# Re-slotting the two-section software pipeline of a fused PixArt block, with matching reorders in the sync and GpSimd streams

A Trainium2 kernel in raw Bass, reviewed for correctness before it was run.

## The reference

~~~python
import numpy as np
import jax
import jax.numpy as jnp
def _softmax(x, axis=-1):
    return jax.nn.softmax(x, axis=axis)
def _gelu(x):
    return jax.nn.gelu(x, approximate=True)
def _silu(x):
    return jax.nn.silu(x)
def _sigmoid(x):
    return jax.nn.sigmoid(x)
def _layernorm(x, axis=-1, eps=1e-05):
    m = jnp.mean(x, axis=axis, keepdims=True)
    v = jnp.var(x, axis=axis, keepdims=True)
    return (x - m) / jnp.sqrt(v + eps)
def _scatter_add(tgt, idx, src, axis=0):
    return tgt.at[idx].add(src)
def _segment_sum(src, seg, n):
    return jax.ops.segment_sum(src, seg, n)
kernel_name = 'mk_pixart_seq_d1_seqx_r4_5fe24f'
def setup_inputs(seed: int=0):
    np.random.seed(seed)
    _w = jnp.asarray
    def _rec_inputs():
        import jax
        import jax.numpy as jnp
        _rk = jax.random.key(seed)
        x = -0.0002928 + 1 * jax.random.normal(jax.random.fold_in(_rk, 1), (16, 256, 256), jnp.float32)
        _lenS = 256 - jax.random.randint(jax.random.fold_in(_rk, 7), (16,), 0, max(1, 256 // 4) + 1, jnp.int32)
        _lenS2 = 256 - jax.random.randint(jax.random.fold_in(_rk, 8), (16,), 0, max(1, 256 // 4) + 1, jnp.int32)
        cond_1024 = 0.0061147 + 1.02565 * jax.random.normal(jax.random.fold_in(_rk, 11), (16, 256), jnp.float32)
        _ctx_1024P = jax.random.normal(jax.random.fold_in(_rk, 12), (16, 16, 256), jnp.float32)
        _ctx_1024c = jax.random.dirichlet(jax.random.fold_in(_rk, 512), 0.3 * jnp.ones((16,), jnp.float32), (16, 256))
        _ctx_1024t = jnp.einsum('bsk,bkd->bsd', _ctx_1024c, _ctx_1024P)
        _ctx_1024t = _ctx_1024t * jax.lax.rsqrt(jnp.mean(jnp.square(_ctx_1024t)) + 1e-12) * 0.953939
        ctx_1024 = -0.00265004 + 0.998804 * (_ctx_1024t + 0.3 * jax.random.normal(jax.random.fold_in(_rk, 612), (16, 256, 256), jnp.float32))
        return (x, cond_1024, ctx_1024)
    x, cond_1024, ctx_1024 = _rec_inputs()
    def _L0_xcond_setup():
        import jax, jax.numpy as jnp
        import numpy as np
        LN_EPS = 1e-06
        def _ln(x):
            mu = jnp.mean(x, axis=-1, keepdims=True)
            var = jnp.var(x, axis=-1, keepdims=True)
            return (x - mu) * jax.lax.rsqrt(var + LN_EPS)
        key = jax.random.key(seed)
        H, NH = (256, 16)
        B, N, S = (4, 256, 77)
        MLP = int(H * 4.0)
        ks = jax.random.split(key, 20)
        s = 1.0 / np.sqrt(H)
        return {'x': jax.random.normal(ks[0], (B, N, H), jnp.float32), 'c': jax.random.normal(ks[1], (B, H), jnp.float32), 'context': jax.random.normal(ks[2], (B, S, H), jnp.float32), 'W_mod': jax.random.normal(ks[3], (H, 6 * H), jnp.float32) * s, 'b_mod': jnp.zeros((6 * H,), jnp.float32), 'W_qkv': jax.random.normal(ks[4], (H, 3 * H), jnp.float32) * s, 'b_qkv': jnp.zeros((3 * H,), jnp.float32), 'W_proj': jax.random.normal(ks[5], (H, H), jnp.float32) * s, 'b_proj': jnp.zeros((H,), jnp.float32), 'W_qc': jax.random.normal(ks[6], (H, H), jnp.float32) * s, 'b_qc': jnp.zeros((H,), jnp.float32), 'W_kvc': jax.random.normal(ks[7], (H, 2 * H), jnp.float32) * s, 'b_kvc': jnp.zeros((2 * H,), jnp.float32), 'W_cproj': jax.random.normal(ks[8], (H, H), jnp.float32) * s, 'b_cproj': jnp.zeros((H,), jnp.float32), 'W_mlp1': jax.random.normal(ks[9], (H, MLP), jnp.float32) * s, 'b_mlp1': jnp.zeros((MLP,), jnp.float32), 'W_mlp2': jax.random.normal(ks[10], (MLP, H), jnp.float32) * (1.0 / np.sqrt(MLP)), 'b_mlp2': jnp.zeros((H,), jnp.float32)}
    _L0_xcond_all = _L0_xcond_setup()
    _L0_xcond_in = {k: v for k, v in _L0_xcond_all.items() if k in ('W_mod', 'b_mod', 'W_qkv', 'b_qkv', 'W_proj', 'b_proj', 'W_qc', 'b_qc', 'W_kvc', 'b_kvc', 'W_cproj', 'b_cproj', 'W_mlp1', 'b_mlp1', 'W_mlp2', 'b_mlp2')}
    del _L0_xcond_all
    return {'x': x, 'cond_1024': cond_1024, 'ctx_1024': ctx_1024, 'L0_xcond_W_mod': _L0_xcond_in['W_mod'], 'L0_xcond_b_mod': _L0_xcond_in['b_mod'], 'L0_xcond_W_qkv': _L0_xcond_in['W_qkv'], 'L0_xcond_b_qkv': _L0_xcond_in['b_qkv'], 'L0_xcond_W_proj': _L0_xcond_in['W_proj'], 'L0_xcond_b_proj': _L0_xcond_in['b_proj'], 'L0_xcond_W_qc': _L0_xcond_in['W_qc'], 'L0_xcond_b_qc': _L0_xcond_in['b_qc'], 'L0_xcond_W_kvc': _L0_xcond_in['W_kvc'], 'L0_xcond_b_kvc': _L0_xcond_in['b_kvc'], 'L0_xcond_W_cproj': _L0_xcond_in['W_cproj'], 'L0_xcond_b_cproj': _L0_xcond_in['b_cproj'], 'L0_xcond_W_mlp1': _L0_xcond_in['W_mlp1'], 'L0_xcond_b_mlp1': _L0_xcond_in['b_mlp1'], 'L0_xcond_W_mlp2': _L0_xcond_in['W_mlp2'], 'L0_xcond_b_mlp2': _L0_xcond_in['b_mlp2']}
def reference(x, cond_1024, ctx_1024, L0_xcond_W_mod, L0_xcond_b_mod, L0_xcond_W_qkv, L0_xcond_b_qkv, L0_xcond_W_proj, L0_xcond_b_proj, L0_xcond_W_qc, L0_xcond_b_qc, L0_xcond_W_kvc, L0_xcond_b_kvc, L0_xcond_W_cproj, L0_xcond_b_cproj, L0_xcond_W_mlp1, L0_xcond_b_mlp1, L0_xcond_W_mlp2, L0_xcond_b_mlp2):
    import jax
    import jax.numpy as jnp
    def _L0_xcond_ref(x, c, context, W_mod, b_mod, W_qkv, b_qkv, W_proj, b_proj, W_qc, b_qc, W_kvc, b_kvc, W_cproj, b_cproj, W_mlp1, b_mlp1, W_mlp2, b_mlp2):
        import jax, jax.numpy as jnp
        import numpy as np
        LN_EPS = 1e-06
        def _ln(x):
            mu = jnp.mean(x, axis=-1, keepdims=True)
            var = jnp.var(x, axis=-1, keepdims=True)
            return (x - mu) * jax.lax.rsqrt(var + LN_EPS)
        B, N, H = x.shape
        NH = 16
        hd = H // NH
        scale = hd ** (-0.5)
        c_proj = jax.nn.silu(c) @ W_mod + b_mod
        shift_a, scale_a, gate_a, shift_m, scale_m, gate_m = jnp.split(c_proj, 6, axis=-1)
        def modulate(t, shift, sc):
            return t * (1 + sc[:, None]) + shift[:, None]
        x_norm = modulate(_ln(x), shift_a, scale_a)
        qkv = x_norm @ W_qkv + b_qkv
        q, k, v = jnp.split(qkv, 3, axis=-1)
        q = q.reshape(B, N, NH, hd).transpose(0, 2, 1, 3)
        k = k.reshape(B, N, NH, hd).transpose(0, 2, 1, 3)
        v = v.reshape(B, N, NH, hd).transpose(0, 2, 1, 3)
        attn_w = jax.nn.softmax(jnp.einsum('bhqd,bhkd->bhqk', q, k) * scale, axis=-1)
        attn_out = jnp.einsum('bhqk,bhkd->bhqd', attn_w, v)
        attn_out = attn_out.transpose(0, 2, 1, 3).reshape(B, N, H)
        attn_out = attn_out @ W_proj + b_proj
        x = x + gate_a[:, None] * attn_out
        S = context.shape[1]
        q_c = _ln(x) @ W_qc + b_qc
        kv_c = _ln(context) @ W_kvc + b_kvc
        k_c, v_c = jnp.split(kv_c, 2, axis=-1)
        q_c = q_c.reshape(B, N, NH, hd).transpose(0, 2, 1, 3)
        k_c = k_c.reshape(B, S, NH, hd).transpose(0, 2, 1, 3)
        v_c = v_c.reshape(B, S, NH, hd).transpose(0, 2, 1, 3)
        c_attn_w = jax.nn.softmax(jnp.einsum('bhqd,bhsd->bhqs', q_c, k_c) * scale, axis=-1)
        c_attn_out = jnp.einsum('bhqs,bhsd->bhqd', c_attn_w, v_c)
        c_attn_out = c_attn_out.transpose(0, 2, 1, 3).reshape(B, N, H)
        c_attn_out = c_attn_out @ W_cproj + b_cproj
        x = x + c_attn_out
        x_norm2 = modulate(_ln(x), shift_m, scale_m)
        h = jax.nn.gelu(x_norm2 @ W_mlp1 + b_mlp1)
        h = h @ W_mlp2 + b_mlp2
        x = x + gate_m[:, None] * h
        return x
    x = _L0_xcond_ref(x, cond_1024, ctx_1024, L0_xcond_W_mod, L0_xcond_b_mod, L0_xcond_W_qkv, L0_xcond_b_qkv, L0_xcond_W_proj, L0_xcond_b_proj, L0_xcond_W_qc, L0_xcond_b_qc, L0_xcond_W_kvc, L0_xcond_b_kvc, L0_xcond_W_cproj, L0_xcond_b_cproj, L0_xcond_W_mlp1, L0_xcond_b_mlp1, L0_xcond_W_mlp2, L0_xcond_b_mlp2)
    return x
_drawn_inputs = setup_inputs
def setup_inputs(seed=0):
    import zlib
    import numpy as np
    out = dict(_drawn_inputs(seed))
    spreads = {'L0_xcond_b_mod': (0.0, 0.1),
     'L0_xcond_b_qkv': (0.0, 0.1),
     'L0_xcond_b_proj': (0.0, 0.1),
     'L0_xcond_b_qc': (0.0, 0.571),
     'L0_xcond_b_kvc': (0.0, 0.1),
     'L0_xcond_b_cproj': (0.0, 0.1),
     'L0_xcond_b_mlp1': (0.0, 0.1),
     'L0_xcond_b_mlp2': (0.0, 0.1)}
    factors = {}
    for name, (base, spread) in spreads.items():
        noise = np.random.default_rng([zlib.crc32(name.encode()), seed]).standard_normal(out[name].shape)
        drawn = base * np.exp(spread * noise) if base else spread * noise
        out[name] = jnp.asarray(drawn.astype(out[name].dtype))
    for name, factor in factors.items():
        out[name] = (out[name] * factor).astype(out[name].dtype)
    return out
~~~

## The kernel before

This version passed the check below.

Parts that the change does not touch are left out, as marked.

~~~python
import concourse.bass as bass
from concourse import mybir
from contextlib import ExitStack
fp32 = mybir.dt.float32
f32r = mybir.dt.float32r
ALU = mybir.AluOpType
ACT = mybir.ActivationFunctionType
AXIS = mybir.AxisListType
B, N, H, NH, MLP = 16, 256, 256, 16, 1024
HD = H // NH
CB = H // 128
NB = N // 128
FB = MLP // 128
PAIRS = NH // 2
EPS = 1e-6
SCALE = HD ** -0.5
HI, LO = 0, 1
PLAN = {
    "A": [("scan_x", 0, 0, 0), ("attend_y", -2, 0, 0),
          ("split_y1", -2, 0, 0),
          ("stats_c", -1, 0, 0),
          ("up0", -3, 0, 1), ("up1", -3, 0, 1),
          ("pv_x3", -1, 1, 1),
          ("max_y1", -2, 2, 2),
          ("norm_x1", -1, 2, 2),
          ("apply_c", -1, 3, 3),
          ("out_x", -1, 4, 4),
          ("stats_y", -1, 5, 5),
          ("T_c", -1, 5, 6),
          ("pv_y0", -2, 5, 6), ("up2", -3, 6, 7), ("up3", -3, 6, 7), ("apply_y", -1, 7, 7),
          ("split_x0", 0, 8, 8),
          ("k_y", -1, 8, 9), ("T_y", -1, 8, 9),
          ("pv_y1", -2, 9, 9), ("max_x0", 0, 9, 10),
          ("q_y", -1, 10, 11), ("v_x", 0, 12, 12),
          ("norm_y0", -2, 12, 13), ("pv_y2", -2, 13, 13)],
    "B": [("scan_y", -1, 0, 0), ("attend_x", 0, 0, 0),
          ("split_x1", 0, 0, 0),
          ("stats_x", 1, 0, 0),
          ("down0", -3, 0, 1),
          ("pv_y3", -2, 1, 1),
          ("max_x1", 0, 2, 2),
          ("norm_y1", -2, 2, 2), ("apply_x", 1, 3, 3),
          ("out_y", -2, 4, 4),
          ("stats_m", -2, 5, 5), ("pv_x0", 0, 5, 5),
          ("T_x", 1, 6, 6), ("apply_m", -2, 7, 7),
          ("k_x", 1, 8, 8), ("split_y0", -1, 8, 8),
          ("q_x", 1, 9, 9), ("T_m", -2, 9, 10),
          ("pv_x1", 0, 9, 9), ("max_y0", -1, 10, 11),
          ("v_y", -1, 11, 12),
          ("norm_x0", 0, 12, 13), ("pv_x2", 0, 13, 13), ("down1", -3, 14, 15)],
}
STAGES = [(name, shift) for section in "AB" for name, shift, _, _ in PLAN[section]]
RANK = {name: i for i, (name, _) in enumerate(STAGES)}
SHIFT = dict(STAGES)
FIRST, LAST = -1, B + 2
LOOP = (4, B - 1)
UPS = [f"up{u}" for u in range(FB // 2)]
ACT_USES = {n: 1 for n in ("T_y", "T_c", "q_y", "k_y", "T_x", "T_m", "q_x", "k_x", *UPS)}
BANK_USES = ACT_USES | {n: 1 for n in ("out_x", "max_x0", "max_x1", "v_x", "out_y", "max_y0", "max_y1", "v_y",
                                       "down0", "down1")}
SCANS = {"scan_x": NH, "scan_y": NH}
ATTENDS = {"attend_x": NH, "attend_y": NH}
GROUPS = {f"pv_{s}{g}": 1 for s in "xy" for g in range(4)}
HALVES = {f"norm_{s}{h}": 1 for s in "xy" for h in range(2)}
NORMS = {"stats_c": 1, "stats_y": 1, "stats_m": 1, "stats_x": 1}
LOADS = {"x": {"q_x": 12}, "y": {"q_y": 12}}
MAXIMA = {"split_x0": 1, "split_x1": 1, "split_y0": 1, "split_y1": 1}
ROWS = [{"max_x0": 2, "max_y0": 2}, {"max_x1": 2, "max_y1": 2}]
LINKS = {n: 1 for n in ("stats_c", "stats_y", "stats_x", "stats_m", "T_x", "T_m", *MAXIMA)}
def build(nc, x, cond, ctx_in, W_mod, b_mod, W_qkv, b_qkv, W_proj, b_proj, W_qc, b_qc, W_kvc, b_kvc,
          W_cproj, b_cproj, W_mlp1, b_mlp1, W_mlp2, b_mlp2, out):
    def before(per, t, stage):
        def at(step, clamp):
            total = 0
            for name, n in per.items():
                ran = step + SHIFT[name] + (1 if RANK[name] < RANK[stage] else 0)
                total += n * (min(max(ran, 0), B) if clamp else ran)
            return total
        if isinstance(t, int):
            return at(t, True)
        slope = at(1, False) - at(0, False)
        base = at(0, False)
        return t * slope + base if slope else base
    def bank_of(t, stage, use):
        return (before(BANK_USES, t if isinstance(t, int) else LOOP[0], stage) + use) % 2
    def wait(eng, sem, value):
        if not isinstance(value, int) or value > 0:
            eng.wait_ge(sem, value)
    def head_of(half, g, j):
        return (2 * (2 * half + g) + j // 2) + PAIRS * (j % 2)
    es = ExitStack()
    with es:
        def sb(name, shape, dt=fp32):
            return es.enter_context(nc.sbuf_tensor(name, shape, dt))
        def sem(name):
            return es.enter_context(nc.semaphore(name))
        def dram(name, shape, dt=fp32):
            return nc.dram_tensor(name, shape, dt, kind="Internal").ap()
        WT = sb("WT", [128, 2, 4 * 2048], f32r)
        def weight(start, blocks, cols):
            return [WT[:, part, start:start + blocks * cols].rearrange("p (c n) -> p c n", c=blocks)
                    for part in (HI, LO)]
        w_qkv = weight(0, CB, 3 * H)
        w_qc = weight(1536, CB, H)
        w_kvc = weight(2048, CB, 2 * H)
        w_proj = weight(3072, 2, H)
        w_cproj = weight(3584, 2, H)
        w_mlp1 = weight(4096, CB, MLP)
        w_mlp2 = weight(6144, FB, H)
        QS = {s: sb(f"QS_{s}", [128, PAIRS, N], f32r) for s in "xy"}
        KS = {s: sb(f"KS_{s}", [128, PAIRS, N], f32r) for s in "xy"}
        V = {s: sb(f"V_{s}", [128, NB, NH, 32]) for s in "xy"}
        P = sb("P", [128, 8, NB, N])
        SQ = sb("SQ", [128, 2, 2, N], f32r)
        SK = sb("SK", [128, 2, 2, N], f32r)
        xT_x = sb("xT_x", [128, 2, CB, N], f32r)
        xT_y = sb("xT_y", [128, 2, CB, N], f32r)
        xT_c = sb("xT_c", [128, 2, CB, N], f32r)
        xT_m = sb("xT_m", [128, 2, CB, N], f32r)
        HH = sb("HH", [128, 2, FB, N], f32r)
        HF = sb("HF", [128, 2, 2, N])
        xn_a = sb("xn_a", [128, NB, H])
        xn_b = sb("xn_b", [128, NB, H])
        x_in = sb("x_in", [128, NB, H])
        c_in = sb("c_in", [128, NB, H])
        x1 = sb("x1", [128, NB, H])
        x1_bias = sb("x1_bias", [128, NB, H])
        x2 = sb("x2", [128, NB, H])
        x2_bias = sb("x2_bias", [128, NB, H])
        x_bias = sb("x_bias", [128, NB, H])
        y = sb("y", [128, NB, H])
        xm = sb("xm", [128, CB, N])
        gated = xm
        PT = sb("PT", [128, 2, 8, 32])
        PN = sb("PN", [128, 8, 2, HD])
        PO = sb("PO", [128, N])
        OT = sb("OT", [128, 2, 2, N], f32r)
        rsum = sb("rsum", [128, 2, 8])
        MX = sb("MX", [128, NB, 2, 2, PAIRS // 2])
        MH = sb("MH", [128, 2, NB, 2, 2, PAIRS // 2], f32r)
        MT = [sb(f"MT{i}", [NH, N], f32r) for i in range(2)]
        stats = sb("stats", [128, 4, 6])
        mv = sb("mv", [128, 4, 2])
        rstd = sb("rstd", [128, 4])
        var_eps = sb("var_eps", [128, 4])
        minus_half = sb("minus_half", [128, 4])
        eps = sb("eps", [128, 4])
        spare = sb("spare", [128, 1])
        ident = sb("ident", [128, 128])
        bias_cols = sb("bias_cols", [128, 64])
        bc_v = {"x": sb("bc_v_x", [128, H]), "y": sb("bc_v_y", [128, H])}
        bc_proj = sb("bc_proj", [128, H])
        bc_cproj = sb("bc_cproj", [128, H])
        bc_mlp2 = sb("bc_mlp2", [128, H])
        gb_a = sb("gb_a", [128, H])
        gb_m = sb("gb_m", [128, H])
        gate_a = sb("gate_a", [128, H])
        gate_m = sb("gate_m", [128, H])
        mod_x = sb("mod_x", [128, 4])
# ... lines 160 to 169 left out
        scan_bank = [es.enter_context(nc.psum_tensor(f"scan{i}", [128, 512], fp32)) for i in range(2)]
        score_bank = [es.enter_context(nc.psum_tensor(f"score{i}", [128, 512], fp32)) for i in range(2)]
        pv_bank = [es.enter_context(nc.psum_tensor(f"pv{i}", [128, 512], fp32)) for i in range(2)]
        bank = [es.enter_context(nc.psum_tensor(f"bank{i}", [128, 512], fp32)) for i in range(2)]
# ... lines 174 to 232 left out
                return [turned(0, 2 * H), plain(2 * H, 3 * H), turned(3 * H, 5 * H), plain(5 * H, 6 * H),
                        turned(6 * H, 8 * H)]
            if i == 1:
                return [turned(0, H), plain(H, 2 * H), turned(2 * H, 3 * H), plain(3 * H, 8 * H)]
            return [plain(0, 2048)]
        block = es.enter_context(nc.Block())
        def steps(eng, step):
            for t in range(FIRST, LOOP[0]):
                yield_step(step, t)
            with eng.Fori(LOOP[0], LOOP[1]) as t:
                step(t, lambda name: True)
            for t in range(LOOP[1], LAST + 1):
                yield_step(step, t)
        def yield_step(step, t):
            step(t, lambda name: 0 <= t + SHIFT[name] < B)
        def section(letter, t, has, slot, tasks, column=2):
            for s in range(NH):
                slot(s)
                for stage in PLAN[letter]:
                    name = stage[0]
                    if stage[column] == s and name in tasks and has(name):
                        tasks[name](t)
        MODC, QKVC, QCC, KVCC, MLPC = 0, 12, 18, 20, 24
        PARTS = ((HI, HI), (HI, LO), (LO, HI))
        @block.sync
        def _(sp):
            sp.dma_start(cond_sb[:, 0, :], cond).then_inc(s_small, 16)
            for start, src in ((MODC, b_mod), (QKVC, b_qkv), (QCC, b_qc), (KVCC, b_kvc), (MLPC, b_mlp1)):
                rows = src.rearrange("(k p) -> k p", p=128)
                sp.dma_start(bias_rows[start:start + rows.shape[0], :], rows).then_inc(s_small, 16)
            for i in range(2):
                sp.dma_start(gate_bias[:, i * H:(i + 1) * H],
                             b_mod[(3 * i + 2) * H:(3 * i + 3) * H].partition_broadcast(B)).then_inc(s_small, 16)
            stage_w = P[:, :, :, :].rearrange("p a b c -> p (a b c)")
            sp.dma_start(stage_w[:, 0:CB * 6 * H].rearrange("p (c n) -> p c n", c=CB),
                         W_mod.rearrange("(c p) n -> p c n", p=128)).then_inc(s_wmod, 16)
            for dst, src in ((bc_v["x"], b_qkv[2 * H:3 * H]), (bc_v["y"], b_kvc[H:2 * H]), (bc_proj, b_proj),
                             (bc_cproj, b_cproj), (bc_mlp2, b_mlp2)):
                sp.dma_start(dst[:, :], src.partition_broadcast(128)).then_inc(s_const, 16)
            def load_weights(i):
                if i < 2:
                    sp.wait_ge(s_mod, 2)
                else:
                    sp.wait_ge(s_weight_lo, i - 1)
                to = stage_w[:, (i % 2) * 2048:(i % 2 + 1) * 2048]
                if i == 0:
                    sp.dma_start(to[:, 0:1536].rearrange("p (c n) -> p c n", c=CB),
                                 W_qkv.rearrange("(c p) n -> p c n", p=128)).then_inc(s_weight[i], 16)
                    sp.dma_start(to[:, 1536:2048].rearrange("p (c n) -> p c n", c=CB),
                                 W_qc.rearrange("(c p) n -> p c n", p=128)).then_inc(s_weight[i], 16)
                elif i == 1:
                    sp.dma_start(to[:, 0:1024].rearrange("p (c n) -> p c n", c=CB),
                                 W_kvc.rearrange("(c p) n -> p c n", p=128)).then_inc(s_weight[i], 16)
                    for k, w in enumerate((W_proj, W_cproj)):
                        dst = to[:, 1024 + 512 * k:1536 + 512 * k].rearrange("p (c n) -> p c n", c=2)
                        for g in range(2):
                            for j in range(4):
                                row = 32 * j + HD * g
                                for half in range(2):
                                    head = head_of(half, g, j)
                                    sp.dma_start(dst[row:row + HD, half, :],
                                                 w[head * HD:(head + 1) * HD, :]).then_inc(s_weight[i], 16)
                elif i == 2:
                    sp.dma_start(to.rearrange("p (c n) -> p c n", c=CB),
                                 W_mlp1.rearrange("(c p) n -> p c n", p=128)).then_inc(s_weight[i], 16)
                else:
                    sp.dma_start(to.rearrange("p (c n) -> p c n", c=FB),
                                 W_mlp2.rearrange("(c p) n -> p c n", p=128)).then_inc(s_weight[i], 16)
            sp.wait_ge(s_modC, 1)
            sp.dma_start(d_mod.rearrange("b p k -> p b k"), mod_all[:, :, :]).then_inc(s_modD, 16)
            load_weights(0)
            sp.wait_ge(s_modC, 2)
            sp.dma_start(d_gate, gate_all).then_inc(s_modD, 16)
            sp.wait_ge(s_modD, 32)
            def stack(t, s, which, half):
                src, dst, parts = {"q": (SQ, QS[s], (HI, HI, LO)), "k": (SK, KS[s], (HI, LO, HI))}[which]
                if half == 0:
                    sp.wait_ge(s_bank_done, before(BANK_USES, t, f"{which}_{s}") + 1)
                for par in range(2):
                    for c, part in enumerate(parts):
                        row = 64 * par + HD * c
                        sp.dma_start(dst[row:row + HD, 4 * half:4 * half + 4, :].bitcast(fp32),
                                     src[64 * half:64 * half + 64, part, par, :].bitcast(fp32))\
                            .then_inc(s_load[s][half], 16)
            def second_halves(t, s, attend, has):
                wait(sp, s_score_full, before(ATTENDS, t, attend) + (NH if has(attend) else 0))
                stack(t, s, "k", 1)
                stack(t, s, "q", 1)
            def rows(t, s, half):
                sp.wait_ge(s_bank_done, before(BANK_USES, t, f"max_{s}{half}") + 1)
                for par in range(2):
                    row = 64 * par + 3 * HD
                    sp.dma_start(QS[s][row:row + 2, 4 * half:4 * half + 4, :].bitcast(fp32),
                                 MT[half][8 * par:8 * par + 8, :].bitcast(fp32)).then_inc(s_row[half], 16)
            def step(t, has):
                if has("down0"):
                    wait(sp, s_y, (t - 3) * 2)
                    sp.dma_start(gate_m[:, :], d_gate[t - 3, H:2 * H].partition_broadcast(128)).then_inc(s_gate_m, 16)
                if has("max_y1"):
                    rows(t, "y", 1)
                if has("T_m"):
                    sp.dma_start(mod_m[:, :], d_mod[t - 2, :, 4:8]).then_inc(s_modm, 16)
                if has("scan_x"):
                    wait(sp, s_x1, t)
                    sp.dma_start(gate_a[:, :], d_gate[t, 0:H].partition_broadcast(128)).then_inc(s_gate_a, 16)
                if has("scan_x"):
                    wait(sp, s_xn_c, t)
                    sp.dma_start(c_in[:, :, :], ctx_in[t].rearrange("(a p) c -> p a c", p=128)).then_inc(s_c, 16)
                if has("k_y"):
                    stack(t, "y", "k", 0)
                if has("max_x0"):
                    rows(t, "x", 0)
                if has("q_y"):
                    stack(t, "y", "q", 0)
                if has("stats_x"):
                    wait(sp, s_x_bias, t + 1)
                    sp.dma_start(x_in[:, :, :], x[t + 1].rearrange("(a p) c -> p a c", p=128)).then_inc(s_x, 16)
                    sp.dma_start(mod_x[:, :], d_mod[t + 1, :, 0:4]).then_inc(s_modx, 16)
                if isinstance(t, int) and t == FIRST:
                    load_weights(1)
                    load_weights(2)
                if has("q_y"):
                    second_halves(t, "y", "attend_y", has)
                if isinstance(t, int) and t == 0:
                    load_weights(3)
                if has("max_x1"):
                    rows(t, "x", 1)
                if has("k_x"):
                    stack(t, "x", "k", 0)
                    stack(t, "x", "q", 0)
                if has("max_y0"):
                    rows(t, "y", 0)
                if has("q_x"):
                    second_halves(t, "x", "attend_x", has)
                if has("down1"):
                    sp.wait_ge(s_y, (t - 3) * 2 + 2)
                    sp.dma_start(out[t - 3].rearrange("(a p) c -> p a c", p=128), y[:, :, :]).then_inc(s_out, 16)
            steps(sp, step)
            sp.wait_ge(s_out, 16 * B)
        @block.gpsimd
        def _(pool):
            nc.gpsimd.memset(ident[:, :], 0.0).then_inc(s_pool, 1)
            pool.wait_ge(s_pool, 1)
            nc.gpsimd.affine_select(out=ident[:, :], in_=ident[:, :], compare_op=ALU.not_equal, fill=1.0, base=0,
                                    pattern=[[-1, 128]], channel_multiplier=1).then_inc(s_ident, 1)
            nc.gpsimd.memset(V["x"][:, :, :, :], 1.0)
            nc.gpsimd.memset(V["y"][:, :, :, :], 1.0).then_inc(s_ident, 1)
            nc.gpsimd.memset(KS["x"][:, :, :].bitcast(fp32), 1.0)
            nc.gpsimd.memset(KS["y"][:, :, :].bitcast(fp32), 1.0).then_inc(s_ident, 1)
            nc.gpsimd.memset(eps[:, :], EPS)
            nc.gpsimd.memset(minus_half[:, :], -0.5).then_inc(s_ident, 1)
            pool.wait_ge(s_ident, 4)
            pool.wait_ge(s_const, 16 * 5)
            def deviation(t, stage, n):
                pool.wait_ge(s_mv, before(NORMS, t, stage) + 1)
                nc.gpsimd.tensor_tensor(var_eps[:, 0:n], mv[:, 0:n, 1], eps[:, 0:n], ALU.add).then_inc(s_eps, 1)
                pool.wait_ge(s_eps, before(NORMS, t, stage) + 1)
                nc.gpsimd.tensor_tensor(rstd[:, 0:n], var_eps[:, 0:n], minus_half[:, 0:n], ALU.pow).then_inc(s_rstd, 1)
            def hidden_low(t, u):
                pool.wait_ge(s_bank_done, before(BANK_USES, t, f"up{u}") + 1)
                nc.gpsimd.tensor_tensor(HH[:, LO, 2 * u:2 * u + 2, :], HF[:, u % 2, :, :],
                                        HH[:, HI, 2 * u:2 * u + 2, :].bitcast(fp32),
                                        ALU.subtract).then_inc(s_hidden_lo, 1)
            def step(t, has):
                if has("stats_c"):
                    deviation(t, "stats_c", 2)
                if has("up0"):
                    hidden_low(t, 0)
                    hidden_low(t, 1)
                if has("stats_y"):
                    deviation(t, "stats_y", 2)
                if has("up0"):
                    hidden_low(t, 2)
                    hidden_low(t, 3)
                if has("scan_x"):
                    pool.wait_ge(s_gate_a, t * 16 + 16)
                    nc.gpsimd.tensor_tensor(gb_a[:, :], gate_a[:, :], bc_proj[:, :], ALU.mult).then_inc(s_gb_a, 1)
                    pool.wait_ge(s_x, t * 16 + 16)
                    pool.wait_ge(s_gb_a, t + 1)
                    for a in range(NB):
                        last = nc.gpsimd.tensor_tensor(x_bias[:, a, :], x_in[:, a, :], gb_a[:, :], ALU.add)
                    last.then_inc(s_x_bias, 1)
                if has("up0"):
                    pool.wait_ge(s_gate_m, (t - 3) * 16 + 16)
                    nc.gpsimd.tensor_tensor(gb_m[:, :], gate_m[:, :], bc_mlp2[:, :], ALU.mult).then_inc(s_gb_m, 1)
                    pool.wait_ge(s_gb_m, t - 2)
                    for a in range(NB):
                        last = nc.gpsimd.tensor_tensor(x2_bias[:, a, :], x2[:, a, :], gb_m[:, :], ALU.add)
                    last.then_inc(s_x2_bias, 1)
                if has("stats_x"):
                    deviation(t, "stats_x", 2)
                if has("stats_m"):
                    deviation(t, "stats_m", 2)
                if has("stats_y"):
                    for a in range(NB):
                        last = nc.gpsimd.tensor_tensor(x1_bias[:, a, :], x1[:, a, :], bc_cproj[:, :], ALU.add)
                    last.then_inc(s_x1_bias, 1)
            steps(pool, step)
        @block.tensor
        def _(pe):
            pe.wait_ge(s_ident, 3)
            pe.wait_ge(s_small, 16 * 8)
            pe.wait_ge(s_bias_rows, 1)
            nc.tensor.transpose(scan_bank[0][:, 0:32], bias_rows, ident[0:32, 0:32])
            nc.tensor.transpose(scan_bank[0][:, 32:64], turned_rows, ident[0:32, 0:32])
            pe.wait_ge(s_silu, 1)
            for c in range(CB):
                last = nc.tensor.transpose(scan_bank[1][:, c * B:(c + 1) * B],
                                           cond_sb[:, 2, c * 128:(c + 1) * 128], ident[0:B, 0:B])
            last.then_inc(s_startT, 1)
            pe.wait_ge(s_startC, 1)
            pe.wait_ge(s_wmod, 16)
            wmod = P[:, :, :, :].rearrange("p a b c -> p (a b c)")[:, 0:CB * 6 * H].rearrange("p (c n) -> p c n", c=CB)
            for k, blk in enumerate((0, 1, 2, 3, 6, 7, 8, 9)):
                for c in range(CB):
                    last = nc.tensor.matmul(score_bank[0][:, k * B:(k + 1) * B], wmod[:, c, blk * 128:(blk + 1) * 128],
                                            silu_T[:, c, :], start=(c == 0), stop=(c == CB - 1))
            last.then_inc(s_mod, 1)
            for i in range(2):
                for c in range(CB):
                    last = nc.tensor.matmul(score_bank[1][0:B, i * H:(i + 1) * H], silu_T[:, c, :],
                                            wmod[:, c, (3 * i + 2) * H:(3 * i + 3) * H],
                                            start=(c == 0), stop=(c == CB - 1))
            last.then_inc(s_mod, 1)
            pe.wait_ge(s_modC, 2)
            def take(t, stage, use):
                wait(pe, s_bank_done, before(BANK_USES, t, stage) + use - 1)
                return bank[bank_of(t, stage, use)]
            def transposes(t, stage, use, src):
                to = take(t, stage, use)
                for c in range(CB):
                    for a in range(NB):
                        last = nc.tensor.transpose(to[:, c * N + a * 128:c * N + (a + 1) * 128],
                                                   src[:, a, c * 128:(c + 1) * 128], ident[:, :])
                last.then_inc(s_bank_full, 1)
            def columns(t, stage, use, w, xT, blocks):
                to = take(t, stage, use)
                for i, blk in enumerate(blocks):
                    n = 0
                    for c in range(CB):
                        for a, b in PARTS:
                            last = nc.tensor.matmul(to[:, i * N:(i + 1) * N], w[a][:, c, blk * 128:(blk + 1) * 128],
                                                    xT[:, b, c, :], start=(n == 0), stop=(n == 3 * CB - 1))
                            n += 1
                last.then_inc(s_bank_full, 1)
            def tokens(to, xT, w, c0, blocks, at, a):
                n = 0
                for c in range(blocks):
                    for i, j in PARTS:
                        last = nc.tensor.matmul(to[:, at:at + H], xT[:, i, c, a * 128:(a + 1) * 128],
                                                w[j][:, c, c0:c0 + H], start=(n == 0), stop=(n == 3 * blocks - 1))
                        n += 1
                return last
            def values(t, stage, w, c0, xT):
                to = take(t, stage, 0)
                for a in range(NB):
                    last = tokens(to, xT, w, c0, CB, a * H, a)
                last.then_inc(s_bank_full, 1)
            def maxima(t, stage, half):
                to = take(t, stage, 0)
                pe.wait_ge(s_max, before(MAXIMA, t, stage))
                for a in range(NB):
                    last = nc.tensor.transpose(to[0:NH, a * 128:(a + 1) * 128],
                                               MH[:, half, a, :, :, :].rearrange("p a b c -> p (a b c)").bitcast(fp32),
                                               ident[:, :])
                last.then_inc(s_bank_full, 1)
            def outputs(t, stage, w, attend):
                to = take(t, stage, 0)
                pe.wait_ge(s_OT, before(HALVES, t, f"norm_{attend}1") + 1)
                for a in range(NB):
                    last = tokens(to, OT, w, 0, 2, a * H, a)
                last.then_inc(s_bank_full, 1)
            def up(t, u):
                if u == 0:
                    pe.wait_ge(s_bank_done, before(BANK_USES, t - 1, "T_m") + 1)
                columns(t, f"up{u}", 0, w_mlp1, xT_m, (2 * u, 2 * u + 1))
            def down(t, a):
                if a == 0:
                    pe.wait_ge(s_hidden_lo, (t - 3) * 4 + 4)
                to = take(t, f"down{a}", 0)
                tokens(to, HH, w_mlp2, 0, FB, 0, a).then_inc(s_bank_full, 1)
            def transposed(t, stage, ready, count, src):
                pe.wait_ge(ready, count)
                transposes(t, stage, 0, src)
            def split_of(t, stage):
                pe.wait_ge(s_bank_done, before(BANK_USES, t, stage) + 1)
            def product(t, stage, after, w, xT, blocks):
                split_of(t, after)
                columns(t, stage, 0, w, xT, blocks)
            def weighted(t, s, grp):
                half, g = divmod(grp, 2)
                section_start = {"x3": "scan_x", "y3": "scan_y", "x": "scan_y", "y": "scan_x"}
                start = section_start[f"{s}3" if grp == 3 else s]
# ... lines 526 to 536 left out
            tasks = {
                **{f"up{u}": lambda t, u=u: up(t, u) for u in range(FB // 2)},
                **{f"pv_{s}{g}": lambda t, s=s, g=g: weighted(t, s, g) for s in "xy" for g in range(4)},
                "v_x": lambda t: values(t, "v_x", w_qkv, 2 * H, xT_x),
                "v_y": lambda t: values(t, "v_y", w_kvc, H, xT_c),
                "out_x": lambda t: outputs(t, "out_x", w_proj, "x"),
                "T_y": lambda t: transposed(t, "T_y", s_xn_y, t, xn_a),
                "T_c": lambda t: transposed(t, "T_c", s_xn_c, t, xn_b),
                "q_y": lambda t: product(t, "q_y", "T_y", w_qc, xT_y, (0, 1)),
                "k_y": lambda t: product(t, "k_y", "T_c", w_kvc, xT_c, (0, 1)),
                "max_x0": lambda t: maxima(t, "max_x0", 0),
                "max_x1": lambda t: maxima(t, "max_x1", 1),
                "down0": lambda t: down(t, 0),
                "T_x": lambda t: transposed(t, "T_x", s_xn_x, t + 2, xn_b),
                "down1": lambda t: down(t, 1),
                "out_y": lambda t: outputs(t, "out_y", w_cproj, "y"),
                "T_m": lambda t: transposed(t, "T_m", s_xn_m, t - 1, xn_a),
                "q_x": lambda t: product(t, "q_x", "T_x", w_qkv, xT_x, (0, 1)),
                "k_x": lambda t: product(t, "k_x", "T_x", w_qkv, xT_x, (2, 3)),
                "max_y0": lambda t: maxima(t, "max_y0", 0),
                "max_y1": lambda t: maxima(t, "max_y1", 1),
            }
# ... lines 559 to 597 left out
        def _(act):
# ... lines 599 to 638 left out
            tasks = {
                **{f"up{u}": lambda t, u=u: up(t, u) for u in range(FB // 2)},
                "T_y": lambda t: copied(t, "T_y", xT_y),
                "T_c": lambda t: copied(t, "T_c", xT_c),
                "q_y": lambda t: projected(t, "q_y", SQ, 32 + QCC),
                "k_y": lambda t: projected(t, "k_y", SK, 32 + KVCC),
                "T_x": lambda t: modulated(t, "T_x", mod_x, s_modx, (t + 1) * 16 + 16),
                "T_m": lambda t: modulated(t, "T_m", mod_m, s_modm, (t - 2) * 16 + 16),
                "q_x": lambda t: projected(t, "q_x", SQ, 32 + QKVC),
                "k_x": lambda t: projected(t, "k_x", SK, 32 + QKVC + 2),
            }
            def heads(letter, t, has, attend):
# ... lines 651 to 670 left out
        def _(dve):
# ... lines 672 to 782 left out
            def copy_maxima(t, s, half):
# ... lines 784 to 786 left out
                nc.vector.tensor_copy(MT[half][:, :], src[0:NH, 0:N]).then_inc(s_bank_done, 1)
            def out_x(t):
                src = full(t, "out_x")
                for a in range(NB):
                    last = nc.vector.tensor_tensor(gated[:, a, :], src[:, a * H:(a + 1) * H], gate_a[:, :], ALU.mult)
                last.then_inc(s_bank_done, 1)
                dve.wait_ge(s_bank_done, before(BANK_USES, t, "out_x") + 1)
                dve.wait_ge(s_x_bias, t)
                wait(dve, s_x1_bias, t - 1)
                nc.vector.tensor_tensor(x1[:, :, :], gated[:, :, :], x_bias[:, :, :], ALU.add).then_inc(s_x1, 1)
            def out_y(t):
                src = full(t, "out_y")
                dve.wait_ge(s_x1_bias, t - 1)
                wait(dve, s_x2_bias, t - 2)
# ... lines 801 to 814 left out
            def stats_c(t):
                dve.wait_ge(s_c, t * 16)
                stats_of(t, "stats_c", (c_in,))
            def stats_y(t):
                dve.wait_ge(s_x1, t)
                stats_of(t, "stats_y", (x1,))
            def stats_x(t):
                dve.wait_ge(s_x, (t + 1) * 16 + 16)
                stats_of(t, "stats_x", (x_in,))
            def stats_m(t):
                dve.wait_ge(s_bank_done, before(BANK_USES, t, "out_y") + 1)
                stats_of(t, "stats_m", (x2,))
            tasks = {
                **{f"up{u}": lambda t, u=u: up(t, u) for u in range(FB // 2)},
                **{f"norm_{s}{half}": lambda t, s=s, half=half: normalise(t, s, half)
                   for s in "xy" for half in range(2)},
                "out_x": out_x,
                "stats_y": stats_y,
                "stats_c": stats_c,
                "apply_c": lambda t: apply(t, "apply_c", ((c_in, xn_b, s_xn_c),)),
                "apply_y": lambda t: apply(t, "apply_y", ((x1, xn_a, s_xn_y),)),
                "T_y": lambda t: split_copied(t, "T_y", xT_y),
                "T_c": lambda t: split_copied(t, "T_c", xT_c),
                "q_y": lambda t: projected(t, "q_y", SQ, 32 + QCC),
                "k_y": lambda t: projected(t, "k_y", SK, 32 + KVCC),
                "split_x0": lambda t: split_maxima(t, "x", 0),
                "max_x0": lambda t: copy_maxima(t, "x", 0),
                "v_y": lambda t: values(t, "y"),
                "split_x1": lambda t: split_maxima(t, "x", 1),
                "max_x1": lambda t: copy_maxima(t, "x", 1),
                "stats_x": stats_x,
                "apply_x": lambda t: apply(t, "apply_x", ((x_in, xn_b, s_xn_x),)),
                "down0": lambda t: down(t, 0),
                "T_x": lambda t: split_modulated(t, "T_x", xT_x),
                "down1": lambda t: down(t, 1),
                "out_y": out_y,
                "stats_m": stats_m,
                "apply_m": lambda t: apply(t, "apply_m", ((x2, xn_a, s_xn_m),)),
                "T_m": lambda t: split_modulated(t, "T_m", xT_m),
                "q_x": lambda t: projected(t, "q_x", SQ, 32 + QKVC),
                "k_x": lambda t: projected(t, "k_x", SK, 32 + QKVC + 2),
                "split_y0": lambda t: split_maxima(t, "y", 0),
                "max_y0": lambda t: copy_maxima(t, "y", 0),
                "v_x": lambda t: values(t, "x"),
                "split_y1": lambda t: split_maxima(t, "y", 1),
                "max_y1": lambda t: copy_maxima(t, "y", 1),
# ... lines 861 to 879 left out
_INS = ["x", "cond_1024", "ctx_1024"] + ["L0_xcond_" + n for n in (
    "W_mod", "b_mod", "W_qkv", "b_qkv", "W_proj", "b_proj", "W_qc", "b_qc", "W_kvc", "b_kvc",
    "W_cproj", "b_cproj", "W_mlp1", "b_mlp1", "W_mlp2", "b_mlp2")]
def kernel(**inputs):
# ... lines 884 to 888 left out
    for name in _INS:
        a = np.ascontiguousarray(inputs[name])
        arrays["in_" + name] = a
        args.append(nc.dram_tensor("in_" + name, a.shape, mybir.dt.from_np(a.dtype), kind="ExternalInput").ap())
    args.append(nc.dram_tensor("out_x", (B, N, H), fp32, kind="ExternalOutput").ap())
    build(nc, *args)
    r = run_bass_kernel_spmd(nc, [arrays], core_ids=[0])
    return r.results[0]["out_x"]
~~~

## The change

The change rebalances `PLAN`, the table that places each stage in one of 16 slots of sections A and B. Normalisations move closer to their last P·V group, `T_y` moves ahead of `k_y`, `q_y` follows `k_y` directly, and `up2`/`up3` and `v_x` move late in section A. The q-stack DMA and the GpSimd `hidden_low(2)`/`hidden_low(3)` work are reordered to match. Semaphore targets and bank parities follow automatically from `RANK`.

~~~diff
--- before.py
+++ after.py
@@ -20,34 +20,33 @@
           ("split_y1", -2, 0, 0),
           ("stats_c", -1, 0, 0),
           ("up0", -3, 0, 1), ("up1", -3, 0, 1),
           ("pv_x3", -1, 1, 1),
+          ("norm_x1", -1, 1, 1),
           ("max_y1", -2, 2, 2),
-          ("norm_x1", -1, 2, 2),
-          ("apply_c", -1, 3, 3),
-          ("out_x", -1, 4, 4),
-          ("stats_y", -1, 5, 5),
+          ("out_x", -1, 3, 4),
+          ("stats_y", -1, 4, 4), ("apply_c", -1, 4, 4),
           ("T_c", -1, 5, 6),
-          ("pv_y0", -2, 5, 6), ("up2", -3, 6, 7), ("up3", -3, 6, 7), ("apply_y", -1, 7, 7),
+          ("pv_y0", -2, 5, 6), ("apply_y", -1, 6, 6), ("T_y", -1, 7, 8),
           ("split_x0", 0, 8, 8),
-          ("k_y", -1, 8, 9), ("T_y", -1, 8, 9),
-          ("pv_y1", -2, 9, 9), ("max_x0", 0, 9, 10),
-          ("q_y", -1, 10, 11), ("v_x", 0, 12, 12),
-          ("norm_y0", -2, 12, 13), ("pv_y2", -2, 13, 13)],
+          ("k_y", -1, 8, 9), ("q_y", -1, 9, 10), ("pv_y1", -2, 9, 10),
+          ("max_x0", 0, 10, 11),
+          ("up2", -3, 11, 12), ("up3", -3, 11, 12),
+          ("norm_y0", -2, 13, 13), ("pv_y2", -2, 13, 13), ("v_x", 0, 14, 15)],
     "B": [("scan_y", -1, 0, 0), ("attend_x", 0, 0, 0),
           ("split_x1", 0, 0, 0),
-          ("stats_x", 1, 0, 0),
           ("down0", -3, 0, 1),
-          ("pv_y3", -2, 1, 1),
+          ("pv_y3", -2, 1, 1), ("norm_y1", -2, 1, 1),
           ("max_x1", 0, 2, 2),
-          ("norm_y1", -2, 2, 2), ("apply_x", 1, 3, 3),
-          ("out_y", -2, 4, 4),
+          ("stats_x", 1, 2, 2),
+          ("apply_x", 1, 4, 4),
+          ("out_y", -2, 4, 5),
           ("stats_m", -2, 5, 5), ("pv_x0", 0, 5, 5),
-          ("T_x", 1, 6, 6), ("apply_m", -2, 7, 7),
-          ("k_x", 1, 8, 8), ("split_y0", -1, 8, 8),
-          ("q_x", 1, 9, 9), ("T_m", -2, 9, 10),
-          ("pv_x1", 0, 9, 9), ("max_y0", -1, 10, 11),
-          ("v_y", -1, 11, 12),
+          ("T_x", 1, 6, 7), ("apply_m", -2, 7, 7),
+          ("split_y0", -1, 8, 8), ("k_x", 1, 8, 9),
+          ("q_x", 1, 9, 10), ("pv_x1", 0, 9, 10),
+          ("T_m", -2, 10, 11), ("max_y0", -1, 11, 12),
+          ("v_y", -1, 12, 13),
           ("norm_x0", 0, 12, 13), ("pv_x2", 0, 13, 13), ("down1", -3, 14, 15)],
 }
 STAGES = [(name, shift) for section in "AB" for name, shift, _, _ in PLAN[section]]
 RANK = {name: i for i, (name, _) in enumerate(STAGES)}
@@ -339,12 +338,12 @@
                     wait(sp, s_xn_c, t)
                     sp.dma_start(c_in[:, :, :], ctx_in[t].rearrange("(a p) c -> p a c", p=128)).then_inc(s_c, 16)
                 if has("k_y"):
                     stack(t, "y", "k", 0)
+                if has("q_y"):
+                    stack(t, "y", "q", 0)
                 if has("max_x0"):
                     rows(t, "x", 0)
-                if has("q_y"):
-                    stack(t, "y", "q", 0)
                 if has("stats_x"):
                     wait(sp, s_x_bias, t + 1)
                     sp.dma_start(x_in[:, :, :], x[t + 1].rearrange("(a p) c -> p a c", p=128)).then_inc(s_x, 16)
                     sp.dma_start(mod_x[:, :], d_mod[t + 1, :, 0:4]).then_inc(s_modx, 16)
@@ -400,19 +399,19 @@
                     hidden_low(t, 0)
                     hidden_low(t, 1)
                 if has("stats_y"):
                     deviation(t, "stats_y", 2)
-                if has("up0"):
-                    hidden_low(t, 2)
-                    hidden_low(t, 3)
                 if has("scan_x"):
                     pool.wait_ge(s_gate_a, t * 16 + 16)
                     nc.gpsimd.tensor_tensor(gb_a[:, :], gate_a[:, :], bc_proj[:, :], ALU.mult).then_inc(s_gb_a, 1)
                     pool.wait_ge(s_x, t * 16 + 16)
                     pool.wait_ge(s_gb_a, t + 1)
                     for a in range(NB):
                         last = nc.gpsimd.tensor_tensor(x_bias[:, a, :], x_in[:, a, :], gb_a[:, :], ALU.add)
                     last.then_inc(s_x_bias, 1)
+                if has("up0"):
+                    hidden_low(t, 2)
+                    hidden_low(t, 3)
                 if has("up0"):
                     pool.wait_ge(s_gate_m, (t - 3) * 16 + 16)
                     nc.gpsimd.tensor_tensor(gb_m[:, :], gate_m[:, :], bc_mlp2[:, :], ALU.mult).then_inc(s_gb_m, 1)
                     pool.wait_ge(s_gb_m, t - 2)
~~~

## The check

The check is the build for the chip, then a run in the instruction-level simulator with its race detector on. The run must end, and the outputs must be finite and agree with the reference within bounds. The ways it can end:

A. it passes
B. a data race: two accesses to the same memory (SBUF, PSUM or DRAM) that nothing orders, a PSUM bank conflict among them
C. a semaphore race: a wait that different increments can meet, or an increment or clear that is not ordered with a wait and can change what the wait sees
D. deadlock or hang: instructions wait on each other for ever, whether the build finds the cycle, the simulator stops, or the run times out
E. NaN or inf turns up in an output or on the way
F. wrong values: finite, but they differ from the reference by more than the check allows
G. a read of memory that was never written or still holds another tile's data, or an access out of bounds
H. the build refuses the kernel: no space, an operand or instruction that the hardware rules do not allow, or a check of the builder such as low-precision accumulation
I. the chip stops the program with an error

## The review, before the run

**Plan order against RANK.** `before` matches the order in which PE, ACT and DVE run their stages if both slot columns never decrease within a section. New A, PE column: 0…0,1,1,2,3,4,4,5,5,6,7,8,8,9,9,10,11,11,13,13,14. The other column ends 11,12,12,13,13,15. Both columns of B also never decrease. A steady trip has 22 bank uses, which is even, so `bank_of` stays valid in the loop.

**Progress.**
- `T_c` (PE slot 5) needs `apply_c` (DVE slot 4), and `T_y` (PE 7) needs `apply_y` (DVE 6).
- `up3` (PE 11) needs `max_x0` evacuated (DVE 11), after PE has already issued its slot 11 work.
- GpSimd now does `x_bias` before `hidden_low(2)`. It needs `gate_a`, whose DMA waits for `out_x` at slot 4.
- No cycle found.

**Buffers that look safe.**
- `xT_m`: `up2`/`up3` still precede `T_m` on PE.
- `HH`: `down0` waits for all four low parts.
- `QS_y`/`KS_y` first halves: `k_y` stays at PE slot 8 and `q_y` moves to 9, and the stack DMA waits on their `s_bank_done`.
- `xn_b`: `T_c` still precedes `apply_x`.
- `xm`/`gated`: the order `out_x`, `T_x`, `T_m` is kept.
- `V["x"]`: `v_x` still follows `pv_x3` and precedes `pv_x0`.
- `x_in`, `c_in`, `x_bias`: their semaphore chains are unchanged.

**Least trusted: the shared LayerNorm statistics.** Every normalisation uses the same two rows. `deviation(t, "stats_c", 2)` and `deviation(t, "stats_y", 2)` both read `mv[:, 0:n, 1]` and write `var_eps[:, 0:n]` and `rstd[:, 0:n]` with n = 2. Nothing is indexed by stage, and the diff leaves this code alone.

The old DVE order in A was `stats_c`, `apply_c`, `stats_y`, `apply_y`. Each apply needs the `rstd` from GpSimd, so GpSimd had finished reading `mv` before the next stats stage wrote it. The new order is `stats_c`, `out_x`, `stats_y`, `apply_c`, `apply_y`. B keeps its pairs: `stats_x` 2, `apply_x` 4, `stats_m` 5, `apply_m` 7.

Take t = 1, the first trip with both stages (shift -1). DVE writes `mv[:, 0:2]` in `stats_c`, and GpSimd wakes on `s_mv` to read it. DVE then writes the same rows in `stats_y`. What could order that GpSimd read before this write?
- `stats_y` waits only `dve.wait_ge(s_x1, t)`, which is DVE's own increment.
- `out_x` waits `s_x_bias` ≥ t and `s_x1_bias` ≥ t-1, both produced by GpSimd in the previous trip.
- `norm_x1` and `max_y1` depend on PE. In the trips, PE waits on GpSimd only through `s_hidden_lo` in `down0`, in section B.
- `up2`, which should need `hidden_low(0)` to free its `HF` slot, now sits at slot 12, after `stats_y`.

No visible edge remains. The Trainium skill's architecture overview describes engines as independent streams synchronised only by semaphores, so the gap in time does not help. This is an unordered GpSimd read against a DVE write of `mv`, and the detector should report it in trip 1. Only an `s_eps` or `s_rstd` wait inside the omitted `stats_of` would close it, and the old order gave no reason for one.

**Values would be wrong even with such a wait.** `stats_y` replaces the context mean, and its deviation replaces the context `rstd`. If `apply_c` counts `NORMS` by its own rank, it now waits for both stats stages. It would then normalise `c_in` with the statistics of `x1`, which corrupts `k_c` and `v_c`. The hi/lo float32r splits suggest that the kernel aims at tight agreement. The race should come first.

No new shapes, dtypes or allocations appear, so a build refusal or an uninitialised read is unlikely.

A 3%, B 70%, C 2%, D 3%, E 1%, F 19%, G 1%, H 0.5%, I 0.5%

Forecast: B

## The result

The version failed with a data race.

~~~text
RaceCondition: Single-core race (core 0)
WRITE(mv) without proper synchronization with prior op READ(mv) which is Pool instruction #21, but this WRITE is only synchronized with Pool instructions through #20.
Prior Instruction I-677 :  PL TensorTensor wait:S[s_mv]>=3 out=[dt.float32@var_eps_set:[[4, 128], [1, 2]]] in=[dt.float32@mv_set+1:[[8, 128], [2, 2]], dt.float32@eps_set:[[4, 128], [1, 2]]] op=AluOpType.add  update:S[s_eps]++1
Current Instruction I-5393 : DVE BNStatsAggregate out=[dt.float32@mv_set:[[8, 128], [1, 2]]] in=[dt.float32@stats_set:[[24, 128], [1, 6]]] 
~~~

## The repair

A later version passed the same check. Against the failing version:

~~~diff
--- before.py
+++ after.py
@@ -18,19 +18,19 @@
 PLAN = {
     "A": [("scan_x", 0, 0, 0), ("attend_y", -2, 0, 0),
           ("split_y1", -2, 0, 0),
           ("stats_c", -1, 0, 0),
           ("up0", -3, 0, 1), ("up1", -3, 0, 1),
           ("pv_x3", -1, 1, 1),
           ("norm_x1", -1, 1, 1),
           ("max_y1", -2, 2, 2),
           ("out_x", -1, 3, 4),
-          ("stats_y", -1, 4, 4), ("apply_c", -1, 4, 4),
+          ("apply_c", -1, 4, 4), ("stats_y", -1, 4, 4),
           ("T_c", -1, 5, 6),
           ("pv_y0", -2, 5, 6), ("apply_y", -1, 6, 6), ("T_y", -1, 7, 8),
           ("split_x0", 0, 8, 8),
           ("k_y", -1, 8, 9), ("q_y", -1, 9, 10), ("pv_y1", -2, 9, 10),
           ("max_x0", 0, 10, 11),
           ("up2", -3, 11, 12), ("up3", -3, 11, 12),
           ("norm_y0", -2, 13, 13), ("pv_y2", -2, 13, 13), ("v_x", 0, 14, 15)],
     "B": [("scan_y", -1, 0, 0), ("attend_x", 0, 0, 0),
           ("split_x1", 0, 0, 0),
~~~

## Why

**The fault.** All four LayerNorm stages share one set of statistics rows. The two deviations of section A both read `mv[:, 0:n, 1]` and write `var_eps[:, 0:n]` and `rstd[:, 0:n]` with n = 2. A second stats stage may therefore write `mv` only after the first stage's result has been consumed. The old table ensured that by its order, `stats_c`, `apply_c`, `out_x`, `stats_y`, together with the wait for `rstd` that `apply_c` needs. The change placed `("stats_y", -1, 4, 4), ("apply_c", -1, 4, 4)`, so DVE reaches `stats_y` while the results of `stats_c` are still pending.

**Which read the tool names.** The prior instruction is a Pool add with `wait:S[s_mv]>=3` and `update:S[s_eps]++1`. That is the first operation of `deviation`, which waits for `before(NORMS, t, stage) + 1`.

- t = -1: `stats_x` runs with shift +1 on item 0, so `s_mv` reaches 1.
- t = 0: `stats_x` runs on item 1, so it reaches 2. `stats_c`, `stats_y` and `stats_m` have negative shifts and do not run.
- t = 1: `stats_c` has `before` = 2, so its deviation waits for 3.

The read is therefore the `stats_c` deviation of trip 1. Its input `mv_set+1:[[8, 128], [2, 2]]` takes elements 1 and 3, the two variances.

**Which write.** The current instruction is `DVE BNStatsAggregate` into `mv_set:[[8, 128], [1, 2]]`, the mean and variance of row 0. The next stats stage on DVE after `stats_c` is `stats_y` of the same trip, so this is its first aggregate. The message does not print the stage; this follows from the table.

**Why nothing orders them.** The only wait printed in `stats_y` is `dve.wait_ge(s_x1, t)`, which DVE itself increments in `out_x`; the body of `stats_of` is left out. In trip 1 `out_x` waits for `s_x_bias` at 1, a count that GpSimd reached in trip 0, and its `s_x1_bias` wait has the value 0 and is skipped. The tool agrees: the write is ordered only after Pool instructions through #20, and the read is #21, one further on. That fits a DVE whose last knowledge of Pool dates from the previous trip.

**The repair.** One line changes: `("apply_c", -1, 4, 4), ("stats_y", -1, 4, 4)`. `apply_c` needs the context `rstd`, so DVE must wait for GpSimd to have produced it. In `deviation`, the power operation that increments `s_rstd` comes after a wait on `s_eps`, which the add increments once it has read `mv`. A DVE wait on `s_rstd` thus puts the `mv` read before everything DVE does later, `stats_y` included. The body of `apply` is left out, so that wait is inferred; the passing run supports it.

This is a cure and does more than quiet the checker. It also keeps the context statistics in `mv` and `rstd` until `apply_c` has used them. No wait was added, and `RANK` recomputes the counts from the new order.

**What is unrelated.** Every other edit survives in the passing version: the earlier `norm_x1` and `norm_y1`, the moved `T_y`, `q_y`, `up2`, `up3` and `v_x`, the section B slots, the q-stack DMA order and the GpSimd `hidden_low` order.

**What is not settled.** The run stopped at the race, so the values of the failing order were not seen. Giving `stats_c` and `stats_y` separate rows of `mv`, `var_eps` and `rstd` should allow the failing order; not run.

## On a chip

Yes, by the code: DVE would write the `x1` statistics over `mv` before `apply_c` runs, so the context would be normalised with the wrong statistics, whichever way the named race falls (this assumes that the omitted `apply` reads the shared `mv` and `rstd`). The race itself is also real there, since the Trainium skill's architecture overview says that engines run independently and synchronise only through semaphores; whether the Pool read would lose it in practice is not run.

## The review in hindsight

The review named the fault, the pair of accesses and the trip. The deciding step was to set the old order against the new order `stats_c`, `out_x`, `stats_y`, `apply_c`, `apply_y`, and to see that both deviations use the same rows of `mv`. It then asked which wait could order the GpSimd read before the DVE write, and went through `s_x1`, `s_x_bias`, `s_x1_bias` and the paths through PE.

It also separated the race from the wrong values that would follow, and said which comes first. It marked the omitted `stats_of` as a place that could have overturned the forecast. The omitted `normalise` and `full`, which DVE also runs between `stats_c` and `stats_y` in that trip, were others; the run shows that no sufficient wait was in any of them.

It placed the race in trip 1 by finding the first trip with both stages. The `s_mv` count of 3 in the message confirms that.

## What to carry to other kernels

When a schedule table is reordered, list the scratch buffers that several stages share without an index, and check that each producer-to-consumer pair still closes before the next producer starts. A consumer that waits on another engine may also be the only edge protecting the buffer, so moving it later can remove an ordering that no line states. Wait counts recomputed from the table keep the arithmetic consistent, but they do not restore a lost edge.
